# A change to a kernel

A Trainium2 kernel in raw Bass. Each change is traced through the code before it is run; then its result is given, and at the end why.

## The inputs

From the reference program:

~~~python
kernel_name = 'mk_flamingo_gated_d2_seqx_r4_7be636'
~~~

The reference program's inputs, by name, type and shape:

~~~text
x: float32 [16, 112, 256]
ctx_1024: float32 [16, 375, 256]
mask_BxS2_ik0: int32 [16, 375]
g_xattn: float32 [2]
g_ffn: float32 [2]
L0_xattn_ln_t_g: float32 [256]
L0_xattn_ln_t_b: float32 [256]
L0_xattn_ln_a_g: float32 [256]
L0_xattn_ln_a_b: float32 [256]
L0_xattn_Wq: float32 [256, 256]
L0_xattn_bq: float32 [256]
L0_xattn_Wk: float32 [256, 256]
L0_xattn_bk: float32 [256]
L0_xattn_Wv: float32 [256, 256]
L0_xattn_bv: float32 [256]
L0_xattn_ln_p_g: float32 [256]
L0_xattn_ln_p_b: float32 [256]
L0_ffn_router_DE: float32 [256, 8]
L0_ffn_w1_eDF: float32 [8, 256, 704]
L0_ffn_w3_eDF: float32 [8, 256, 704]
L0_ffn_w2_eFD: float32 [8, 704, 256]
L0_ffn_ws1_DF: float32 [256, 704]
L0_ffn_ws3_DF: float32 [256, 704]
L0_ffn_ws2_FD: float32 [704, 256]
L1_xattn_w1_w: float32 [256, 256]
L1_xattn_w1_b: float32 [256]
L1_xattn_w2_w: float32 [256, 512]
L1_xattn_w2_b: float32 [256]
L1_ffn_Wr: float32 [256, 8]
L1_ffn_rb: float32 [8]
L1_ffn_W1: float32 [8, 256, 512]
L1_ffn_W2: float32 [8, 512, 256]
L1_ffn_W3: float32 [8, 256, 512]
L1_ffn_Ws1: float32 [256, 512]
L1_ffn_Ws2: float32 [512, 256]
L1_ffn_Ws3: float32 [256, 512]
~~~

## The kernel

This version passes the check below. Parts that the changes do not touch are left out, as marked.

~~~python
from contextlib import ExitStack
import concourse.bass as bass
from concourse import mybir
F32 = mybir.dt.float32
I32 = mybir.dt.int32
ACT = mybir.ActivationFunctionType
ALU = mybir.AluOpType
AX_X = mybir.AxisListType.X
P = 128
NB, T, S, D = 16, 112, 375, 256
KD = D // P
SJ = 3
SR = S // SJ
SPLIT = 112
# ... lines 15 to 20 stand in the diff
EPS = 1e-5
BIG = 3.0e38
GT = 4
GN = GT * T
FIRST, LAST = -4, NB + 5
VECTORS, SMALL = 6, 11
class Layer:
    def __init__(self, n, F, K):
        self.n, self.F, self.K = n, F, K
        self.FC = -(-F // P)
        self.tiles = NB * T * K // P + E - 1
        self.halves = -(-F // 512)
        self.FH = F // self.halves
        self.early = NB // GT - n
        self.lag = 1 - n
        self.loop_hi = 4 + (self.tiles - 4) // 4 * 4
    def rows(self, c):
        return min(P, self.F - c * P)
LAYERS = (Layer(0, 704, 1), Layer(1, 512, 2))
class Arena:
    def __init__(self, *parts):
        self.parts = [[t, a, b] for t, a, b in parts]
    def take(self, *shape):
        n = 1
        for s in shape:
            n *= s
        for part in self.parts:
            t, a, b = part
            if a + n <= b:
                part[1] = a + n
                v = t[:, a:a + n]
                if len(shape) == 2:
                    v = v.rearrange("p (a b) -> p a b", a=shape[0])
                if len(shape) == 3:
                    v = v.rearrange("p (a b c) -> p a b c", a=shape[0], b=shape[1])
                if len(shape) == 4:
                    v = v.rearrange("p (a b c d) -> p a b c d", a=shape[0], b=shape[1], c=shape[2])
                return v
        raise ValueError("arena is full")
class Count:
    def __init__(self, sem, start=0):
        self.sem, self.start = sem, start
    def at(self, value):
        return value + self.start if self.start else value
class Steps:
    def __init__(self, count):
        self.sem, self.n, self.base = count.sem if count else None, 0, 0
# ... lines 68 to 80 left out
def tile_of(t, b):
    return t[0:T, bass.ds(b, 1), :].rearrange("p a d -> p (a d)")
def flamingo(nc, x, ctx, mask, g_xattn, g_ffn, ln_t_g, ln_t_b, ln_a_g, ln_a_b, Wq, bq, Wk, bk, Wv, bv, ln_p_g,
# ... lines 84 to 89 left out
    with stack:
# ... lines 91 to 97 left out
        xn_rows = [nc.dram_tensor(f"xn_rows{l.n}", [NB, T, D], F32, kind="Internal").ap() for l in LAYERS]
        WCOLS = LAYERS[0].F * 4 * E + LAYERS[0].FC * D * E
        W = sb("expert_weights", WCOLS)
        xs_t = sb("x_stream", NB * D)
        xnT_t = sb("xn_turned", KD * NB * T)
        R = sb("work", 7936)
        KT = sb("layer_constants", 1792)
        fixed = sb("fixed", 800)
        ints = sb("ints", 160, I32)
        ps = stack.enter_context(nc.psum_tensor("ps", [P, 8, 512], F32))
        xs = xs_t[:, :].rearrange("p (b d) -> p b d", b=NB)
        xnT = xnT_t[:, :].rearrange("p (k n) -> p k n", k=KD)
        def expert_views(l):
            n13 = E * 4 * l.F
            gu = W[:, 0:n13].rearrange("p (e m k f) -> p e m k f", e=E, m=2, k=KD)
            back = W[:, n13:n13 + E * l.FC * D].rearrange("p (e c d) -> p e c d", e=E, c=l.FC)
# ... lines 114 to 120 left out
        ones = f.take(P)
        before = f.take(T)
# ... lines 123 to 127 left out
        gates_raw, tanh_g = f.take(4), f.take(4)
# ... lines 129 to 144 left out
        def one_layer(kind, name, l):
            return Count(sem(f"{kind}{l.n}_{name}"))
# ... lines 147 to 150 left out
        A, B = [], []
        for l in LAYERS:
# ... lines 153 to 227 left out
            a.xnT_ready = both_layers("a_xnT_ready", l, NB)
# ... lines 229 to 234 left out
            A.append(a)
            m = Ffn()
            if l.n == 0:
# ... lines 238 to 250 stand in the diff
            m.tab = sar.take(NB * l.K, (2 - l.n) * l.tiles)
            m.oht = m.tab[:, :, 0:l.tiles] if l.n == 0 else sar.take(NB * l.K, l.tiles)
            early = m.ohc.rearrange("p n c -> p (n c)")
            (m.sel, m.eq, m.oh0, m.oh1, m.both, m.acc, m.acc2, m.tot, m.rank) = (
                early[:, j * NB * E:(j + 1) * NB * E].rearrange("p (b e) -> p b e", e=E) for j in range(9))
# ... lines 256 to 269 left out
            m.dest = sar.take(NB * l.K)
            m.rev_i, m.thr_i, m.tile_i, m.dest_i = (sar.take(n).bitcast(I32) for n in (E, 14, l.tiles, NB * l.K))
# ... lines 272 to 278 stand in the diff
                g4 = rar.take(4, D)
                m.g = [g4[:, u] for u in range(4)]
            m.gT = rar.take(2, KD, P)
            m.silu = rar.take(l.F)
            m.mid = rar.take(l.F)
            m.midT = rar.take(l.FC, P)
            m.yo = rar.take(2, D)
            m.weights_in = one_layer("f", "weights_in", l)
            m.shared_in = one_layer("f", "shared_in", l)
            m.iota_done = one_layer("f", "iota_done", l)
            m.up_copied = one_layer("f", "up_copied", l)
            m.disp_sel = one_layer("f", "disp_sel", l)
            m.ranks_read = one_layer("f", "ranks_read", l)
            m.disp_pe = one_layer("f", "disp_pe", l)
# ... lines 293 to 345 left out
        def load_expert(eng, l, e4, s):
            g_w, u_w, b_w = expert_w[l.n]
            gu = W[:, 0:E * 4 * l.F].rearrange("p (q f) -> p q f", f=l.F)
            q = l.FC * D // 4
            back = W[:, E * 4 * l.F:E * (4 * l.F + l.FC * D)]
            for m_, w in ((0, g_w), (1, u_w)):
                src = w.rearrange("e d f -> (e d) f")[bass.ds(e4 * (D // 4), D), :].rearrange("(k p) f -> p k f", p=P)
                eng.dma_start(gu[:, bass.ds(e4 + 2 * m_, 2)], src).then_inc(s.sem, 16)
            full = l.F // P
            rows = b_w.rearrange("e f d -> (e f) d")
            eng.dma_start(back[:, bass.ds(e4 * q, full * D)].rearrange("p (c d) -> p c d", d=D),
                          rows[bass.ds(e4 * (l.F // 4), full * P), :].rearrange("(c p) d -> p c d", p=P)
                          ).then_inc(s.sem, 16)
            if full < l.FC:
                r = l.rows(full)
                eng.dma_start(back[0:r, bass.ds(e4 * q + full * D, D)], rows[bass.ds(e4 * (l.F // 4) + full * P, r), :]
                              ).then_inc(s.sem, 16)
        DMAS = [3 + (l.F % P > 0) for l in LAYERS]
        def attention_left(eng, l):
            a = A[l.n]
            eng.wait_ge(a.final_read.sem, a.final_read.at(NB))
            eng.wait_ge(a.logits_ready.sem, a.logits_ready.at(NB))
            eng.wait_ge(a.xnT_ready.sem, a.xnT_ready.at(NB))
            if l.n == 0:
                eng.wait_ge(a.x_done.sem, a.x_done.at(NB))
            eng.wait_ge(a.xb_ready.sem, a.xb_ready.at(NB))
            for s in (a.rows_out0, a.rows_out1):
                eng.wait_ge(s.sem, s.at(16 * NB // 2))
# ... lines 374 to 376 left out
        def run_tiles(eng, l, body, first):
            for i in range(first, l.tiles + 1):
                body(i, i % 4)
        def load_shared(eng, l):
            a, m = A[l.n], B[l.n]
            g_w, u_w, b_w = shared_w[l.n]
            if l.n == 0:
                eng.wait_ge(a.normed.sem, a.normed.at(NB))
            for k_, w in ((0, g_w), (1, u_w)):
                eng.dma_start(m.ws_gu[:, k_], w.rearrange("(k p) f -> p k f", p=P)).then_inc(m.shared_in.sem, 16)
            if l.n == 0:
                eng.wait_ge(a.scores_done.sem, a.scores_done.at(NB))
            full = l.F // P
            eng.dma_start(m.ws_back[:, 0:full], b_w[0:full * P].rearrange("(c p) d -> p c d", p=P)
                          ).then_inc(m.shared_in.sem, 16)
            if full < l.FC:
                eng.dma_start(m.ws_back[0:l.rows(full), full], b_w[full * P:l.F]).then_inc(m.shared_in.sem, 16)
        block = stack.enter_context(nc.Block())
        @block.sync
        def _(sp):
            a = a0 = A[0]
            def x_load(lo, hi):
                sp.dma_start(xs[0:T, lo:hi], x[lo:hi].rearrange("b t d -> t b d")).then_inc(x_in[hi.bit_length() - 2], 16)
            def ctx_load(l, b):
                if not has(b):
                    return
                a = A[l.n]
# ... lines 404 to 411 left out
                rows = ctx[b].rearrange("(p j) d -> p (j d)", j=SJ)
                flat = dst.rearrange("p j d -> p (j d)")
                sp.dma_start(flat[0:SPLIT], rows[0:SPLIT]).then_inc(landed.sem, 16)
                sp.dma_start(flat[SPLIT:SR], rows[SPLIT:SR]).then_inc(landed.sem, 16)
# ... lines 416 to 462 left out
            def experts(l):
# ... lines 464 to 468 left out
                sp.wait_ge(m.shared_done.sem, m.shared_done.at(l.early))
# ... lines 470 to 486 left out
            def back(j, u):
                if due(j - 3):
                    sp.wait_ge(m.fin_ready.sem, m.fin_ready.at(j - 3))
                src = yg[1][0:2 * NB * T, :].rearrange("(k n) d -> n k d", k=2)[bass.ds(j * T, T)]
                sp.dma_start(m.fin[0:T, u], src).then_inc(fin_in[u].sem, 16)
            def store(j, u):
                sp.wait_ge(m.fin_ready.sem, m.fin_ready.at(j + 1))
                sp.dma_start(out[bass.ds(j, 1)].rearrange("a t d -> t (a d)"), tile_of(xs, j)).then_inc(m.out_done.sem, 16)
# ... lines 495 to 504 left out
        def _(act):
# ... lines 506 to 508 left out
            def setup(l):
                a = A[l.n]
                if l.n == 0:
# ... lines 512 to 515 left out
                    nc.scalar.copy(a.WqT, ps[:, 0, :].rearrange("p (k d) -> p k d", k=KD)).then_inc(a.setup_act.sem, 1)
                    nc.scalar.copy(a.WkT, ps[:, 1, :].rearrange("p (k d) -> p k d", k=KD)).then_inc(a.setup_act.sem, 1)
# ... lines 518 to 528 left out
                    nc.scalar.copy(c0[0:T], ps[0:T, 3, 4:5]).then_inc(a.setup_act.sem, 1)
                    act.wait_ge(small_in, 16 * SMALL)
                    nc.scalar.activation(tanh_g, gates_raw, ACT.Tanh).then_inc(tanh_ready, 1)
                else:
                    act.wait_ge(a.setup_pe.sem, a.setup_pe.at(1))
                    nc.scalar.copy(a.w1T, ps[:, 0, :].rearrange("p (k d) -> p k d", k=KD)).then_inc(a.setup_act.sem, 1)
# ... lines 535 to 537 left out
            def attention(l):
                a = A[l.n]
                def body(i, u):
# ... lines 541 to 552 left out
                    if has(b):
# ... lines 554 to 556 left out
                        nc.scalar.copy(xnT[:, :, b * T:(b + 1) * T],
                                       ps[:, 2, KD * T:2 * KD * T].rearrange("p (k t) -> p k t", k=KD)
                                       ).then_inc(a.xnT_ready.sem, 1)
                    b, v = i + 2, (u + 2) % 4
                    if has(b):
                        if due(b - 1):
                            act.wait_ge(a.scores_done.sem, a.scores_done.at(b - 1))
                        nc.scalar.copy(a.kT[:, v % 2], ps[:, 0:KD, 0:S]).then_inc(a.kT_ready.sem, 1)
# ... lines 565 to 601 left out
                    if has(b):
# ... lines 603 to 605 left out
                        nc.scalar.copy(a.pT[0:SR], ps[0:SR, 5, 0:SJ * T].rearrange("p (j t) -> p j t", j=SJ)
                                       ).then_inc(a.pT_ready.sem, 1)
                    b = i - 5 - l.lag
                    if has(b):
                        act.wait_ge(a.router_done.sem, a.router_done.at(b + 1))
                        nc.scalar.activation(tile_of(logits, b), ps[0:T, 3, 264:264 + E], ACT.Copy,
                                             scale=1.0 if l.n == 0 else SCALE).then_inc(a.logits_ready.sem, 1)
                    b, v = i + 2, (u + 2) % 4
                    if has(b):
# ... lines 615 to 619 left out
                                                       scale=ga_c[:, k:k + 1] if l.n == 0 else 1.0)
                        if l.n == 0:
# ... lines 622 to 628 stand in the diff
                nc.scalar.activation(token_w[0:T].rearrange("p b k -> p k b")[:, 0:l.K], m.lw[0:T, 0:l.K], ACT.Sigmoid
                                     ).then_inc(m.gate_ready.sem, 1)
            def shared(l, late=False):
                a, m = A[l.n], B[l.n]
                def group(g):
                    for c in range(l.FC):
                        n = g * l.FC + c
                        r = l.rows(c)
# ... lines 637 to 656 stand in the diff
            def routed(l):
                m = B[l.n]
                C1 = 4
                def turn(i, u):
                    if has(i, l.tiles):
                        act.wait_ge(m.gturn_done.sem, m.gturn_done.at(i + 1))
                        nc.scalar.copy(m.gT[:, u % 2], ps[:, 4, 0:KD * P].rearrange("p (k t) -> p k t", k=KD)
                                       ).then_inc(m.gT_ready.sem, 1)
                def body(i, u):
                    if has(i, l.tiles):
                        for h in range(l.halves):
# ... lines 668 to 671 left out
                            if l.n == 0 and h == 0 and isinstance(i, int) and i == 0:
# ... lines 673 to 689 left out
            act.wait_ge(B[0].rout_done.sem, B[0].rout_done.at(LAYERS[0].tiles))
# ... lines 691 to 697 left out
        def _(pe):
            mm = nc.tensor.matmul
# ... lines 700 to 757 left out
            def attention(l):
                a = A[l.n]
                def body(i, u):
                    b, v = i, u
                    if has(b):
# ... lines 763 to 765 left out
                        pe.wait_ge(a.kT_ready.sem, a.kT_ready.at(b + 1))
# ... lines 767 to 776 left out
                    if due(upto(b, NB)):
                        pe.wait_ge(a.xnT_ready.sem, a.xnT_ready.at(upto(b, NB)))
# ... lines 779 to 785 left out
                    if has(b):
# ... lines 787 to 795 left out
                        if due(b):
                            pe.wait_ge(a.kT_ready.sem, a.kT_ready.at(b))
# ... lines 798 to 829 left out
                    if has(b):
                        pe.wait_ge(a.xnT_ready.sem, a.xnT_ready.at(b + 1))
# ... lines 832 to 836 left out
                    if has(b):
# ... lines 838 to 848 left out
                        for h in range(KD):
                            for k in range(KD):
                                ins = mm(ps[:, 3, h * T:(h + 1) * T], w[:, k, h * P:(h + 1) * P], a.tT[:, k],
                                         start=(k == 0), stop=(k == KD - 1))
                        if l.n == 0:
                            for k in range(KD):
                                ins = mm(ps[0:T, 3, 256:257], a.tT[:, k], wqbk[:, k:k + 1], start=(k == 0),
# ... lines 856 to 858 left out
                    if has(b):
                        pe.wait_ge(a.probs_ready.sem, a.probs_ready.at(b + 1))
                        if due(b):
                            pe.wait_ge(a.pT_ready.sem, a.pT_ready.at(b))
                        for j in range(SJ):
# ... lines 864 to 876 stand in the diff
                n, cols = NB * l.K, (2 - l.n) * l.tiles
                for j in range(n):
                    ins = mm(ps[:, 2, 0:cols], m.ohc[0:T, j], m.tab[0:T, j], start=(j == 0), stop=(j == n - 1))
                ins.then_inc(m.tab_done.sem, 1)
            def shared(l, late=False):
                a, m = A[l.n], B[l.n]
                if late:
# ... lines 884 to 888 left out
                else:
                    pe.wait_ge(a.logits_ready.sem, a.logits_ready.at(NB))
                    pe.wait_ge(a.crossT_ready.sem, a.crossT_ready.at(NB))
                    pe.wait_ge(a.final_read.sem, a.final_read.at(NB))
                    pe.wait_ge(m.shared_in.sem, m.shared_in.at(16 * DMAS[l.n]))
# ... lines 894 to 902 stand in the diff
                        ins = mm(ps[0:T, 4 + j, 0:D], m.midT_s[0:r, c, j * T:(j + 1) * T], m.ws_back[0:r, c],
                                 start=(c == 0), stop=(c == l.FC - 1))
                    if c == l.FC - 1:
                        ins.then_inc(m.shared_done.sem, 1)
                def group(g):
                    for c in range(l.FC):
                        n = g * l.FC + c
                        r = l.rows(c)
                        for half, up_bank, free, done in ((0, c % 2, m.silu_ready, m.gate_done),
                                                          (1, 2 + c % 2, m.mid_ready, m.up_done)):
                            if due(n - 1):
# ... lines 914 to 931 stand in the diff
                else:
                    group(NB // GT - 1)
            def routed(l):
                m = B[l.n]
                g_in = (m.g_in0, m.g_in1, m.g_in2, m.g_in3)
                pe.wait_ge(m.weights_in.sem, m.weights_in.at(16 * DMAS[l.n] * (E - 1 + l.n)))
                if l.n == 0:
                    pe.wait_ge(m.late_in.sem, m.late_in.at(16 * DMAS[0]))
                pe.wait_ge(m.shared_read.sem, m.shared_read.at(GT * l.early))
                C1 = 4
                def turn(i, u):
                    if has(i, l.tiles):
                        u = u % 4
                        pe.wait_ge(g_in[u].sem, g_in[u].at(16 * (i // 4 + 1)
                                                      if isinstance(i, int) else 4 * (i - u) + 16))
# ... lines 947 to 951 left out
                def body(i, u):
                    turn(i + 1, u + 1)
                    if has(i, l.tiles):
                        e = pe.value_load(tile_expert[0:1, bass.ds(i, 1)], min_val=0, max_val=E - 1)
                        pe.wait_ge(m.gT_ready.sem, m.gT_ready.at(i + 1))
                        for half, free, done in ((0, m.rsilu_ready, m.rgate_done), (1, m.rmid_ready, m.rup_done)):
                            for h in range(l.halves):
# ... lines 959 to 965 left out
                                ins.then_inc(done.sem, 1)
# ... lines 967 to 998 left out
        def _(dve):
# ... lines 1000 to 1007 left out
            def weights_before(a):
# ... lines 1009 to 1011 left out
                v_.tensor_tensor(bq_c, bq_c, ps[:, 4, 0:2], ALU.add).then_inc(bias_own, 1)
                v_.tensor_tensor(bk_c, bk_c, ps[:, 4, 2:4], ALU.add).then_inc(bias_own, 1)
# ... lines 1014 to 1018 left out
            def weights_after(a):
# ... lines 1020 to 1022 left out
                v_.tensor_scalar(a.bp, a.bp, tanh_g[:, 0:1], None, ALU.mult).then_inc(a.setup_dve.sem, 1)
# ... lines 1024 to 1030 left out
            def attention(l):
# ... lines 1032 to 1035 left out
                def body(i, u):
# ... lines 1037 to 1043 left out
                    def newton(n):
# ... lines 1045 to 1052 left out
                        else:
                            v_.scalar_tensor_tensor(rstd[:, w1, :] if n == 5 else guess, newt, ROOT[n // 3][1], guess,
                                                    ALU.add, ALU.mult).then_inc(chain.sem, chain.one())
                    newton(0)
                    b, v = i, u
                    if has(b):
# ... lines 1059 to 1061 left out
                        else:
                            mask_in = (a.mask_in0, a.mask_in1)[v % 2]
                            dve.wait_ge(mask_in.sem, mask_in.at(16 * (b // 2 + 1) if isinstance(b, int)
# ... lines 1065 to 1068 left out
                            v_.tensor_tensor_reduce(a.probs[0:T], ps[0:T, 4, 0:S], a.mask_add[0:T, v % 2],
                                                    1.0, -BIG, ALU.add, ALU.max, smax[0:T]).then_inc(own.sem, own.one())
                    newton(1)
                    if has(b) and l.n == 0:
                        dve.wait_ge(own.sem, own.total())
                        v_.scalar_tensor_tensor(smax[0:T], smax[0:T], cq[0:T, v:v + 1], cq[0:T, v:v + 1],
                                                ALU.add, ALU.subtract).then_inc(own.sem, own.one())
# ... lines 1076 to 1081 left out
                    if has(b) and l.n == 1:
                        y_in = a.y_in[b % YR]
                        dve.wait_ge(y_in.sem, y_in.at(16 * (b // YR + 1)))
                        v_.scalar_tensor_tensor(tile_of(xs, b), a.y[0:T, b % YR], tanh_g[0:T, 2:3],
                                                tile_of(xs, b), ALU.mult, ALU.add).then_inc(a.x2_done.sem, 1)
# ... lines 1087 to 1093 left out
                    if has(b):
# ... lines 1095 to 1099 left out
                        v_.bn_stats(bn[0:T, 5], tile_of(xs, b)).then_inc(own.sem, own.one())
# ... lines 1101 to 1139 left out
                    if has(b):
# ... lines 1141 to 1143 left out
                        v_.bn_stats(bn[0:T, 4], tile_of(xs, b)).then_inc(own.sem, own.one())
# ... lines 1145 to 1152 left out
                    if l.n == 0:
                        v_.tensor_scalar(uvar[:, 0:5], mv[:, w, 0:5, 1], EPS, None, ALU.add
                                         ).then_inc(own.sem, own.one())
                        v_.tensor_scalar(uvar[:, 5:6], mv[:, w, 5:6, 1], 1.0 + EPS, EPS * EPS, ALU.mult,
                                         ALU.add).then_inc(own.sem, own.one())
                    else:
                        v_.tensor_scalar(uvar, mv[:, w, :, 1], EPS, None, ALU.add).then_inc(own.sem, own.one())
                    dve.wait_ge(own.sem, own.total())
                    v_.tensor_scalar(guess.bitcast(I32), uvar.bitcast(I32), -0.5, float(0x5f1ffff9), ALU.mult,
                                     ALU.add).then_inc(chain.sem, chain.one())
                def final(b, v):
                    dve.wait_ge(a.final_done.sem, a.final_done.at(b + 1))
                    dve.wait_ge(own.sem, own.total())
                    if l.n == 0:
                        if due(b - 1):
                            dve.wait_ge(a.x_done.sem, a.x_done.at(b - 1))
                        v_.scalar_tensor_tensor(a.cross[0:T, v % 2], ps[0:T, 7, 0:D], rinv[0:T, v:v + 1],
                                                a.vbias[0:T], ALU.mult, ALU.add).then_inc(a.final_read.sem, 1)
                    else:
# ... lines 1172 to 1175 left out
                        v_.scalar_tensor_tensor(tile_of(xs, b), ps[0:T, 7, 0:D], rinv[0:T, v:v + 1],
                                                tile_of(xs, b), ALU.mult, ALU.add).then_inc(a.final_read.sem, 1)
                def tail(i, u):
                    b = i + 2
                    if l.n == 1 and has(b):
                        dve.wait_ge(a.xpart_done.sem, a.xpart_done.at(b + 1))
                        dve.wait_ge(a.xb_ready.sem, a.xb_ready.at(b + 1))
# ... lines 1183 to 1188 stand in the diff
                dve.wait_ge(m.iota_done.sem, m.iota_done.at(6))
                attention_left(dve, l)
# ... lines 1191 to 1197 left out
                (v_.tensor_tensor(m.sel[0:T], logits[0:T], over_b(rb_bc[0:T]), ALU.add) if l.n else
                v_.tensor_copy(m.sel[0:T], logits[0:T])).then_inc(own.sem, own.one())
                dve.wait_ge(own.sem, own.total())
                for k in range(l.K):
                    oh = (m.oh0, m.oh1)[k]
                    v_.tensor_reduce(m.mx[0:T], m.sel[0:T], AX_X, ALU.max).then_inc(own.sem, own.one())
# ... lines 1204 to 1218 left out
                    v_.tensor_reduce(m.lk[0:T, k], m.acc[0:T], AX_X, ALU.add).then_inc(own.sem, own.one())
# ... lines 1220 to 1223 left out
                else:
                    v_.tensor_tensor(m.both[0:T], m.oh0[0:T], m.oh1[0:T], ALU.add).then_inc(m.disp_sel.sem, 1)
# ... lines 1226 to 1229 left out
                v_.tensor_copy(m.dest[0:T], m.dest_i[0:T]).then_inc(own.sem, own.one())
                v_.tensor_copy(m.padf, m.pad_i).then_inc(own.sem, own.one())
# ... lines 1232 to 1240 stand in the diff
                dve.wait_ge(own.sem, own.total())
                src, dst = m.acc, m.acc2
                d = 1
                while d < NB:
                    v_.tensor_copy(dst[0:T, 0:d], src[0:T, 0:d]).then_inc(own.sem, own.one())
                    v_.tensor_tensor(dst[0:T, d:NB], src[0:T, d:NB], src[0:T, 0:NB - d], ALU.add
                                       ).then_inc(own.sem, own.one())
# ... lines 1248 to 1253 stand in the diff
                dve.wait_ge(own.sem, own.total())
                v_.tensor_reduce(m.ntile[0:T], m.cmp[0:T], AX_X, ALU.add).then_inc(own.sem, own.one())
# ... lines 1256 to 1260 left out
                while d < E:
                    v_.tensor_copy(c2[0:T, 0:d], c1[0:T, 0:d]).then_inc(own.sem, own.one())
                    v_.tensor_tensor(c2[0:T, d:E], c1[0:T, d:E], c1[0:T, 0:E - d], ALU.add).then_inc(own.sem, own.one())
# ... lines 1264 to 1270 left out
                v_.tensor_tensor(dst[0:T], src[0:T], tot, ALU.subtract).then_inc(own.sem, own.one())
                dve.wait_ge(own.sem, own.total())
                v_.tensor_tensor(src[0:T], dst[0:T], m.rank[0:T], ALU.add).then_inc(own.sem, own.one())
                dve.wait_ge(own.sem, own.total())
                v_.tensor_tensor(dst[0:T], src[0:T], over_b(c2[0:T]), ALU.add).then_inc(own.sem, own.one())
# ... lines 1276 to 1287 left out
                v_.tensor_reduce(m.texp[0:T], m.tcmp[0:T], AX_X, ALU.add).then_inc(own.sem, own.one())
# ... lines 1289 to 1296 left out
                v_.tensor_scalar(m.padz[0:T], m.tile_no[0:T], 1.0, float(P), ALU.add, ALU.mult).then_inc(own.sem, own.one())
# ... lines 1298 to 1301 left out
                v_.tensor_reduce(m.tlf[0:T], m.oht[0:T], AX_X, ALU.add).then_inc(own.sem, own.one())
# ... lines 1303 to 1320 left out
            def slots(l):
# ... lines 1322 to 1327 left out
                if l.n == 0:
                    v_.tensor_scalar(slot_token[:, 0:l.tiles], found, -1.0, 0.0, ALU.add, ALU.max
                                     ).then_inc(own.sem, own.one())
                    v_.tensor_copy(m.gslot, ps[:, 2, l.tiles:2 * l.tiles]).then_inc(own.sem, own.one())
                else:
                    v_.tensor_scalar(m.slotf, found, -1.0, 0.0, ALU.add, ALU.max).then_inc(own.sem, own.one())
                dve.wait_ge(own.sem, own.total())
                if l.n == 1:
# ... lines 1336 to 1338 left out
                    v_.tensor_tensor(slot_token[:, 0:l.tiles], m.slotf, m.second, ALU.add).then_inc(own.sem, own.one())
                v_.scalar_tensor_tensor(slot_dest[:, 0:l.tiles], found, -1.0, m.padz, ALU.add, ALU.add
                                        ).then_inc(m.tab_read.sem, 1)
                dve.wait_ge(own.sem, own.total())
                dve.wait_ge(m.tab_read.sem, m.tab_read.at(1))
# ... lines 1344 to 1350 stand in the diff
                        r = l.rows(c)
                        dve.wait_ge(m.silu_ready.sem, m.silu_ready.at(n + 1))
# ... lines 1353 to 1375 stand in the diff
                    if has(i, l.tiles):
                        u = u % 4
                        dve.wait_ge(m.rout_done.sem, m.rout_done.at(i + 1))
                        if not isinstance(i, int) or i >= 2:
                            yscat = (m.yscat0, m.yscat1, m.yscat2, m.yscat3)[(u - 2) % 4]
                            j = i - 2
                            dve.wait_ge(yscat.sem, yscat.at(16 * (j // 4 + 1)
                                                          if isinstance(j, int) else 4 * (j - (u - 2) % 4) + 16))
# ... lines 1384 to 1419 left out
            v_.tensor_scalar(token_w[0:T], token_w[0:T], tanh_g[0:T, 3:4], None, ALU.mult).then_inc(own.sem, own.one())
            dve.wait_ge(own.sem, own.total())
            fin_in = (m.fin_in0, m.fin_in1, m.fin_in2, m.fin_in3)
            def add(j, u):
                dve.wait_ge(fin_in[u].sem, fin_in[u].at(16 * (j // 4 + 1) if isinstance(j, int) else 4 * (j - u) + 16))
                xt = tile_of(xs, j)
# ... lines 1426 to 1438 left out
            dve.wait_ge(m.shared_read.sem, m.shared_read.at(NB))
# ... lines 1440 to 1442 left out
        def _(pool):
            g_ = nc.gpsimd
            g_.memset(ident, 0.0).then_inc(ident_ready, 1)
            g_.memset(ones, 1.0).then_inc(ident_ready, 1)
# ... lines 1447 to 1464 left out
            def attention(l):
                a = A[l.n]
                def body(i, u):
                    b = i - 3
                    if l.n == 0 and has(b):
# ... lines 1470 to 1472 left out
                        g_.tensor_scalar(a.cross[0:T, w1], a.cross[0:T, w1], mv[0:T, w1, 3, 0:1], rstd[0:T, w1, 3:4],
                                         ALU.subtract, ALU.mult).then_inc(a.cross_scaled.sem, 1)
                        pool.wait_ge(a.cross_scaled.sem, a.cross_scaled.at(2 * b + 1))
                        g_.tensor_tensor(a.cross[0:T, w1], a.cross[0:T, w1], a.gp[0:T], ALU.mult
                                         ).then_inc(a.cross_scaled.sem, 1)
                        pool.wait_ge(a.cross_scaled.sem, a.cross_scaled.at(2 * b + 2))
                        g_.tensor_tensor(tile_of(xs, b), tile_of(xs, b), a.cross[0:T, w1], ALU.add
                                         ).then_inc(a.x_done.sem, 1)
                    b = i + 3
                    if has(b):
                        offset = a.bp if l.n == 0 else a.b2
                        if l.n == 0 and isinstance(b, int) and b == 0:
                            pool.wait_ge(a.setup_dve.sem, a.setup_dve.at(2))
# ... lines 1486 to 1500 stand in the diff
                g_.iota(m.rev_i, pattern=[[-1, E]], base=E, channel_multiplier=0).then_inc(m.iota_done.sem, 1)
                g_.iota(m.thr_i, pattern=[[P, 14]], base=0, channel_multiplier=0).then_inc(m.iota_done.sem, 1)
                g_.iota(m.tile_i, pattern=[[1, l.tiles]], base=0, channel_multiplier=0).then_inc(m.iota_done.sem, 1)
                g_.iota(m.dest_i, pattern=[[T, NB], [NB * T, l.K]], base=1, channel_multiplier=1
                        ).then_inc(m.iota_done.sem, 1)
# ... lines 1506 to 1513 stand in the diff
                yscat = (m.yscat0, m.yscat1, m.yscat2, m.yscat3)
                g_in = (m.g_in0, m.g_in1, m.g_in2, m.g_in3)
                rows = xn_rows[l.n].rearrange("b t d -> (b t) d")
                def gather(i):
# ... lines 1518 to 1522 left out
                    g_.indirect_dma_start(out=m.g[i % 4], out_offset=None, in_=rows,
# ... lines 1524 to 1527 left out
                for i in range(l.tiles):
# ... lines 1529 to 1531 left out
                    g_.indirect_dma_start(out=yg[l.n][:, :],
                                          out_offset=bass.IndirectOffsetOnAxis(ap=slot_dest[:, i:i + 1], axis=0),
                                          in_=m.yo[:, i % 2], in_offset=None).then_inc(yscat[i % 4].sem, 16)
            for l in LAYERS:
                if l.n == 1:
                    a = A[1]
                    pool.wait_ge(B[0].shared_done.sem, B[0].shared_done.at(NB // GT))
# ... lines 1539 to 1541 left out
                    g_.tensor_scalar(a.b2, a.b2, tanh_g[:, 1:2], None, ALU.mult).then_inc(a.setup_dve.sem, 1)
                    pool.wait_ge(a.setup_dve.sem, a.setup_dve.at(1))
# ... lines 1544 to 1550 stand in the diff
        'L0_ffn_w3_eDF', 'L0_ffn_w2_eFD', 'L0_ffn_ws1_DF', 'L0_ffn_ws3_DF', 'L0_ffn_ws2_FD', 'L1_xattn_w1_w',
        'L1_xattn_w1_b', 'L1_xattn_w2_w', 'L1_xattn_w2_b', 'L1_ffn_Wr', 'L1_ffn_rb', 'L1_ffn_W1', 'L1_ffn_W2',
# ... lines 1553 to 1572 left out
~~~

## The check

Each version is built for the chip and then run in the instruction-level simulator with its race detector on. The run must end, and the outputs must be finite and agree with the reference within bounds. A version can fail by a data race, a semaphore race, a deadlock, NaN or inf, wrong values, a read of memory that it has not written, or a refusal by the build. The simulator fills memory that was never written with NaN and refuses most reads of bytes that still belong to an earlier tile. The race detector takes semaphore waits and drains, with what follows from them, as order. Queue order serves between TensorE's matmuls and transposes, except in the row-tile case below; on another engine it does not order a compute instruction's write after an earlier compute instruction's read, whatever the distance. It also counts as data races, when nothing orders them, two engines on one PSUM bank and 32-partition quadrant, reads included; two matmuls from different row tiles of one tiling mode into one bank and quadrant; and two Pool instructions in which different Q7 cores both read or both write the same 16 partitions, the cores being counted from each operand's start partition. A wait on an engine's compute instruction covers its earlier compute instructions. Most reads of SBUF or PSUM bytes last written under another tensor's name are refused, padding included.

## Change 1, to the kernel above

~~~diff
--- before.py
+++ after.py
@@ -15,6 +15,7 @@
 KV1 = 8
 YR = 4
 LOADS = ({3: 0, 6: 1, 9: 2, 12: 3}, {0: 0, 2: 1, 5: 2, 7: 3, 9: 4, 11: 5, 13: 6, 15: 7})
+DRAIN = NB - 1
 ROOT = ((0.703952253, 0.703952253 * 2.38924456), (0.5 * (1.0 + 3.2e-7), 1.5 * (1.0 + 3.2e-7)))
 E = 8
 SCALE = D ** -0.5
@@ -238,13 +239,14 @@
                 m.midT_s = Arena((R, 0, 2688)).take(l.FC, GN)
                 m.ws_gu = Arena((R, 3072, 5888)).take(2, KD, l.F)
                 m.ws_back = Arena((R, 6400, 7936)).take(l.FC, D)
-                m.silu_s = Arena((KT, 0, 1024)).take(2, GN)
+                m.silu_s = [KT[:, 0:GN], R[:, 5888:5888 + GN]]
             else:
                 far = Arena((W, used1 + 4096, WCOLS))
                 m.ws_gu = far.take(2, KD, l.F)
                 m.ws_back = far.take(l.FC, D)
                 m.midT_s = far.take(l.FC, GN)
-                m.silu_s = far.take(2, GN)
+                silu2 = far.take(2, GN)
+                m.silu_s = [silu2[:, 0], silu2[:, 1]]
                 m.fin = R[:, 1024:3072].rearrange("p (a b c) -> p a b c", a=4, b=2)
             sar = Arena(*spare[0]) if l.n == 0 else Arena((R, 0, 7936), (W, used1, used1 + 4096))
             m.ohc = sar.take(NB * l.K, P)
@@ -272,7 +274,7 @@
             m.col_i = m.tcmp.rearrange("p a b -> p (a b)")[:, 0:P].bitcast(I32)
             if l.n == 0:
                 rar = Arena((R, 0, 2688), (R, 3072, 5888))
-                m.g = [R[:, 2688:2944], R[:, 5888:6144], R[:, 6144:6400], KT[:, 1024:1280]]
+                m.g = [R[:, 2688:2944], KT[:, 448:704], KT[:, 704:960], KT[:, 1024:1280]]
                 m.gslot = R[:, 2944:2944 + l.tiles]
             else:
                 rar = Arena((R, 0, 7936))
@@ -622,7 +624,20 @@
                             ins = nc.scalar.activation(cq[0:T, v:v + 1], ps[0:T, 3, 256:257], ACT.Identity,
                                                        bias=c0[0:T])
                         ins.then_inc(a.q_ready.sem, 1)
+                    if 0 <= i - DRAIN < l.FC:
+                        first_chunk(l, i - DRAIN)
                 loop(l, body)
+            def first_chunk(l, c):
+                m = B[l.n]
+                r = l.rows(c)
+                act.wait_ge(m.gate_done.sem, m.gate_done.at(c + 1))
+                if c > 1:
+                    act.wait_ge(m.mid_ready.sem, m.mid_ready.at(c - 1))
+                nc.scalar.activation(m.silu_s[c % 2][0:r], ps[0:r, 0, 0:GN], ACT.Silu).then_inc(m.silu_ready.sem, 1)
+                act.wait_ge(m.up_done.sem, m.up_done.at(c + 1))
+                nc.scalar.copy(m.midT_s[0:r, c], ps[0:r, 1, 0:GN]).then_inc(m.up_copied.sem, 1)
+                if l.n == 0 and c in (1, 3, 5):
+                    load_expert(act, l, 4 * (4 + c // 2), m.weights_in)
             def gates(l):
                 m = B[l.n]
                 act.wait_ge(m.lk_ready.sem, m.lk_ready.at(1))
@@ -637,20 +652,17 @@
                         act.wait_ge(m.gate_done.sem, m.gate_done.at(n + 1))
                         if due(n - 1):
                             act.wait_ge(m.mid_ready.sem, m.mid_ready.at(n - 1))
-                        nc.scalar.activation(m.silu_s[0:r, c % 2], ps[0:r, c % 2, 0:GN], ACT.Silu
+                        nc.scalar.activation(m.silu_s[c % 2][0:r], ps[0:r, c % 2, 0:GN], ACT.Silu
                                              ).then_inc(m.silu_ready.sem, 1)
-                        if g < 2 or late:
+                        if g == 1 or late:
                             act.wait_ge(m.up_done.sem, m.up_done.at(n + 1))
                             nc.scalar.copy(m.midT_s[0:r, c], ps[0:r, 2 + c % 2, 0:GN]).then_inc(m.up_copied.sem, 1)
-                        if l.n == 0 and g == 0 and c in (1, 3, 5):
-                            load_expert(act, l, 4 * (4 + c // 2), m.weights_in)
                 if late:
                     act.wait_ge(m.shared_done.sem, m.shared_done.at(l.early))
                     group(NB // GT - 1)
                     return
                 act.wait_ge(a.cross_done.sem, a.cross_done.at(NB))
                 act.wait_ge(a.final_done.sem, a.final_done.at(NB))
-                group(0)
                 gates(l)
                 for g in range(1, l.early):
                     group(g)
@@ -864,13 +876,30 @@
                             ins = nc.tensor.transpose(ps[0:SR, 5, j * T:(j + 1) * T],
                                                       a.probs[0:T, j * SR:(j + 1) * SR], ident[0:T, 0:T])
                         ins.then_inc(a.pT_done.sem, 1)
+                    if 0 <= i - DRAIN < l.FC:
+                        first_chunk(l, i - DRAIN)
                 loop(l, body)
+            def first_chunk(l, c):
+                a, m = A[l.n], B[l.n]
+                r = l.rows(c)
+                if c == 0:
+                    pe.wait_ge(m.shared_in.sem, m.shared_in.at(32))
+                    pe.wait_ge(a.kT_ready.sem, a.kT_ready.at(NB))
+                    pe.wait_ge(a.xnT_ready.sem, a.xnT_ready.at(GT))
+                else:
+                    pe.wait_ge(m.silu_ready.sem, m.silu_ready.at(c))
+                    pe.wait_ge(m.up_copied.sem, m.up_copied.at(c))
+                for half, done in ((0, m.gate_done), (1, m.up_done)):
+                    for k in range(KD):
+                        ins = mm(ps[0:r, half, 0:GN], m.ws_gu[:, half, k, c * P:c * P + r], xnT[:, k, 0:GN],
+                                 start=(k == 0), stop=(k == KD - 1))
+                    ins.then_inc(done.sem, 1)
             def ranks(l):
                 m = B[l.n]
                 pe.wait_ge(m.disp_sel.sem, m.disp_sel.at(1))
                 sel = m.both[0:T].rearrange("p b e -> p (b e)")
-                mm(ps[0:T, 4, 0:NB * E], before[0:T], sel, start=True, stop=True)
-                mm(ps[0:T, 5, 0:NB * E], ones[0:T, 0:T], sel, start=True, stop=True).then_inc(m.disp_pe.sem, 1)
+                mm(ps[0:T, 2, 0:NB * E], before[0:T], sel, start=True, stop=True)
+                mm(ps[0:T, 3, 0:NB * E], ones[0:T, 0:T], sel, start=True, stop=True).then_inc(m.disp_pe.sem, 1)
             def table(l):
                 m = B[l.n]
                 pe.wait_ge(m.tab_ready.sem, m.tab_ready.at(1))
@@ -894,9 +923,7 @@
                     pe.wait_ge(a.xnT_ready.sem, a.xnT_ready.at(NB))
                 def back(g, c):
                     pe.wait_ge(m.mid_ready.sem, m.mid_ready.at(g * l.FC + c + 1))
-                    if c == 0 and isinstance(g, int) and g == 0:
-                        pe.wait_ge(m.ranks_read.sem, m.ranks_read.at(2))
-                    elif c == 0:
+                    if c == 0 and g:
                         pe.wait_ge(m.shared_read.sem, m.shared_read.at(g * GT))
                     r = l.rows(c)
                     for j in range(GT):
@@ -914,18 +941,25 @@
                                 pe.wait_ge(free.sem, free.at(n - 1))
                             if g == 2 and c == 0 and half == 1:
                                 pe.wait_ge(m.tab_read.sem, m.tab_read.at(1))
+                            if g == 1 and c == 0:
+                                pe.wait_ge(m.silu_ready.sem, m.silu_ready.at(n))
+                                pe.wait_ge(m.up_copied.sem, m.up_copied.at(n))
+                                if half:
+                                    pe.wait_ge(m.ranks_read.sem, m.ranks_read.at(2))
                             pe.nop(nofuse=True)
                             for k in range(KD):
                                 ins = mm(ps[0:r, up_bank, 0:GN], m.ws_gu[:, half, k, c * P:c * P + r],
                                          xnT[:, k, bass.ds(g * GN, GN)], start=(k == 0), stop=(k == KD - 1))
                             ins.then_inc(done.sem, 1)
-                        if isinstance(g, int) and g == 0 and c == 1:
-                            ranks(l)
                         if c:
                             back(g, c - 1)
                     back(g, l.FC - 1)
                 if not late:
-                    for g in range(l.early):
+                    for c in range(l.FC):
+                        back(0, c)
+                        if c == 2:
+                            ranks(l)
+                    for g in range(1, l.early):
                         group(g)
                         if g == 1:
                             table(l)
@@ -1183,6 +1217,14 @@
                         v_.scalar_tensor_tensor(tile_of(xs, b), ps[0:T, 7, D:2 * D], tanh_a, tile_of(xs, b), ALU.mult,
                                                 ALU.add).then_inc(a.xpart_read.sem, 1)
                 loop(l, body)
+            def results(l, g):
+                m = B[l.n]
+                tanh_f = tanh_g[0:T, 2 + l.n:3 + l.n]
+                dve.wait_ge(m.shared_done.sem, m.shared_done.at(g + 1))
+                for j in range(GT):
+                    xt = tile_of(xs, g * GT + j)
+                    v_.scalar_tensor_tensor(xt, ps[0:T, 4 + j, 0:D], tanh_f, xt, ALU.mult, ALU.add
+                                            ).then_inc(m.shared_read.sem, 1)
             def dispatch(l):
                 a, m = A[l.n], B[l.n]
                 own = Steps(m.own_dve)
@@ -1232,9 +1274,9 @@
                 v_.tensor_copy(m.colf[0:T], m.col_i[0:T]).then_inc(own.sem, own.one())
                 dve.wait_ge(m.disp_pe.sem, m.disp_pe.at(1))
                 tot = m.tot[0:T]
-                v_.tensor_copy(tot, ps[0:T, 5, 0:NB * E].rearrange("p (b e) -> p b e", b=NB)
+                v_.tensor_copy(tot, ps[0:T, 3, 0:NB * E].rearrange("p (b e) -> p b e", b=NB)
                                ).then_inc(m.ranks_read.sem, 1)
-                v_.tensor_copy(m.rank[0:T], ps[0:T, 4, 0:NB * E].rearrange("p (b e) -> p b e", b=NB)
+                v_.tensor_copy(m.rank[0:T], ps[0:T, 2, 0:NB * E].rearrange("p (b e) -> p b e", b=NB)
                                ).then_inc(m.ranks_read.sem, 1)
                 dve.wait_ge(m.ranks_read.sem, m.ranks_read.at(2))
                 v_.tensor_copy(m.acc[0:T], tot).then_inc(own.sem, own.one())
@@ -1248,6 +1290,7 @@
                     dve.wait_ge(own.sem, own.total())
                     src, dst = dst, src
                     d *= 2
+                results(l, 0)
                 count = src[0:T, NB - 1].unsqueeze(2).to_broadcast([T, E, 14])
                 v_.tensor_tensor(m.cmp[0:T], count, m.thr[0:T].unsqueeze(1).to_broadcast([T, E, 14]),
                                  ALU.is_gt).then_inc(own.sem, own.one())
@@ -1344,7 +1387,6 @@
                 dve.nop(nofuse=True).then_inc(m.slots_ready.sem, 1)
             def shared(l, late=False):
                 m = B[l.n]
-                tanh_f = tanh_g[0:T, 2 + l.n:3 + l.n]
                 def middles(g):
                     for c in range(l.FC):
                         n = g * l.FC + c
@@ -1353,23 +1395,16 @@
                         dve.wait_ge(m.up_done.sem, m.up_done.at(n + 1))
                         if c == 0:
                             dve.wait_ge(m.shared_done.sem, m.shared_done.at(g))
-                        v_.tensor_tensor(m.midT_s[0:r, c], m.silu_s[0:r, c % 2], ps[0:r, 2 + c % 2, 0:GN], ALU.mult
+                        v_.tensor_tensor(m.midT_s[0:r, c], m.silu_s[c % 2][0:r], ps[0:r, 2 + c % 2, 0:GN], ALU.mult
                                          ).then_inc(m.mid_ready.sem, 1)
-                def results(g):
-                    dve.wait_ge(m.shared_done.sem, m.shared_done.at(g + 1))
-                    for j in range(GT):
-                        xt = tile_of(xs, g * GT + j)
-                        v_.scalar_tensor_tensor(xt, ps[0:T, 4 + j, 0:D], tanh_f, xt, ALU.mult, ALU.add
-                                                ).then_inc(m.shared_read.sem, 1)
                 if late:
-                    results(NB // GT - 1)
+                    results(l, NB // GT - 1)
                     return
-                results(0)
                 slots(l)
-                results(1)
+                results(l, 1)
                 for g in range(2, l.early):
                     middles(g)
-                    results(g)
+                    results(l, g)
             def routed(l):
                 m = B[l.n]
                 def out(i, u):
@@ -1486,15 +1521,16 @@
                         pool.wait_ge(a.xt_ready.sem, a.xt_ready.at(b + 1))
                         g_.tensor_tensor(tile_of(xs, b), tile_of(xs, b), offset[0:T], ALU.add
                                          ).then_inc(a.xb_ready.sem, 1)
+                    if 0 <= i - DRAIN < l.FC:
+                        middle(l, 0, i - DRAIN, 0)
                 loop(l, body)
-            def shared_middles(l, g, copied):
+            def middle(l, g, c, copied):
                 m = B[l.n]
-                for c in range(l.FC):
-                    r = l.rows(c)
-                    pool.wait_ge(m.silu_ready.sem, m.silu_ready.at(g * l.FC + c + 1))
-                    pool.wait_ge(m.up_copied.sem, m.up_copied.at(copied + c + 1))
-                    g_.tensor_tensor(m.midT_s[0:r, c], m.silu_s[0:r, c % 2], m.midT_s[0:r, c], ALU.mult
-                                     ).then_inc(m.mid_ready.sem, 1)
+                r = l.rows(c)
+                pool.wait_ge(m.silu_ready.sem, m.silu_ready.at(g * l.FC + c + 1))
+                pool.wait_ge(m.up_copied.sem, m.up_copied.at(copied + c + 1))
+                g_.tensor_tensor(m.midT_s[0:r, c], m.silu_s[c % 2][0:r], m.midT_s[0:r, c], ALU.mult
+                                 ).then_inc(m.mid_ready.sem, 1)
             def dispatch(l):
                 a, m = A[l.n], B[l.n]
                 attention_left(pool, l)
@@ -1506,8 +1542,8 @@
                 g_.iota(m.pad_i, pattern=[[P, l.tiles]], base=NB * T * l.K + 1, channel_multiplier=1
                         ).then_inc(m.iota_done.sem, 1)
                 g_.iota(m.col_i, pattern=[[1, P]], base=0, channel_multiplier=0).then_inc(m.iota_done.sem, 1)
-                for g in range(2):
-                    shared_middles(l, g, g * l.FC)
+                for c in range(l.FC):
+                    middle(l, 1, c, l.FC)
                 pool.wait_ge(m.slots_ready.sem, m.slots_ready.at(1))
             def routed(l):
                 m = B[l.n]
@@ -1544,7 +1580,8 @@
                 attention(l)
                 dispatch(l)
                 routed(l)
-            shared_middles(LAYERS[1], NB // GT - 1, 2 * LAYERS[1].FC)
+            for c in range(LAYERS[1].FC):
+                middle(LAYERS[1], NB // GT - 1, c, 2 * LAYERS[1].FC)
 _INS = ['x', 'ctx_1024', 'mask_BxS2_ik0', 'g_xattn', 'g_ffn', 'L0_xattn_ln_t_g', 'L0_xattn_ln_t_b',
         'L0_xattn_ln_a_g', 'L0_xattn_ln_a_b', 'L0_xattn_Wq', 'L0_xattn_bq', 'L0_xattn_Wk', 'L0_xattn_bk',
         'L0_xattn_Wv', 'L0_xattn_bv', 'L0_xattn_ln_p_g', 'L0_xattn_ln_p_b', 'L0_ffn_router_DE', 'L0_ffn_w1_eDF',
~~~

### Trace

1. Hunks in order.
 - Constant `DRAIN = NB - 1` = 15.
 - Layer 0 `silu_s` becomes `KT[:, 0:GN]` and `R[:, 5888:6336]`. Layer 1 keeps its place as two slices.
 - Layer 0 `m.g[1]`, `m.g[2]` move from R 5888:6400 to KT 448:960.
 - ACT: `first_chunk` inside the attention loop (silu from bank 0, copy of up from bank 1, expert loads). `group(0)` is dropped.
 - PE: `first_chunk` in the loop (banks 0, 1; waits on `shared_in`, `kT_ready`, `xnT_ready`, `silu_ready`, `up_copied`). `ranks` goes to banks 2, 3. `back(0, c)` comes after attention, and group 1 gets entry waits.
 - DVE: `results` is lifted out, group 0's call moves into `dispatch`, and the rank reads come from banks 2, 3.
 - Pool: `middle` per chunk, with group 0 inside the loop.

2. Trip count. Layer 0 has F = 704, FC = 6, so chunks run at i = 15..20. Layer 1 has FC = 4, so i = 15..18. Layer 0's logits use `b = i - 5 - l.lag` = i - 6, so batch 15 needs i = 21. The passing loop must reach 21, and all chunks get a turn.

3. Do banks 0 and 1 come free? ACT copies `ps[:, 0:KD, 0:S]` for `b = i + 2`, so the last copy is at i = 13. PE at c = 0 executes `pe.wait_ge(a.kT_ready.sem, a.kT_ready.at(NB))`, which closes the kT use. Other users of those banks in the late attention steps, if any, stand in left-out lines.

4. Chunk handshake, layer 0.
 - c = 0: PE raises gate_done 1 and up_done 1. ACT waits for 1, raises silu_ready 1, then up_copied 1. Pool waits for 1 and 1, then raises mid_ready 1.
 - c = 1: PE waits silu_ready 1 and up_copied 1 before it rewrites banks 0 and 1.
 - c = 2: ACT waits `mid_ready.at(c - 1)` = 1 before reusing `silu_s[0]`.
 - c = 5: ACT waits mid_ready 4, and silu_ready and up_copied end at 6.
 No cycle appears within these: each engine's chunk c depends only on chunk c or earlier elsewhere.

5. Group 1 entry: n = 6. PE waits silu_ready 6 and up_copied 6, so bank 0 and bank 1 readers are done. For half 1, bank 2 waits `ranks_read.at(2)`, covering both DVE copies from banks 2 and 3. Bank 3 at c = 1 follows in PE order. ACT's condition `g == 1 or late` gives up_copied 7..12, and Pool's `middle(l, 1, c, l.FC)` waits 6 + c + 1 = 7..12. Layer 1's late group uses `2 * LAYERS[1].FC` = 8, and its copies give 9..12. The counts agree.

6. `back(0, c)` writes banks 4..7 and has lost the `ranks_read` wait. Ranks no longer use 4 and 5, so nothing of ranks remains to guard. Before it PE waits `final_read` NB, `crossT_ready` NB and `logits_ready` NB. DVE's `results(l, 0)` waits shared_done 1, which PE raises after `ranks` (issued after c == 2). DVE has already consumed `disp_pe` by then, so there is no circle.

7. The new weight wait. PE at c = 0: `pe.wait_ge(m.shared_in.sem, m.shared_in.at(32))`. Who raises `shared_in`? `load_shared` issues two DMAs for `m.ws_gu[:, k_]`, each `.then_inc(m.shared_in.sem, 16)`. It then issues the `ws_back` DMAs with `.then_inc(m.shared_in.sem, 16)` on the same semaphore: two for layer 0 (704 is not a multiple of 128), one for layer 1. Totals are 64 and 48, matching `16 * DMAS[l.n]`. The former wait asked for the whole total, while the new one asks for the first half or two thirds.

8. Can the back-weight DMAs be in flight while PE waits for 32? Layer 0 issues them after `scores_done.at(NB)`. That count belongs to the scores of batch 15, produced in PE's body with `b, v = i, u` at i = 15, ahead of `first_chunk(l, 0)` at the end of the same body. So the increment that releases `ws_back` precedes the shared_in wait. The issuing queue never waits for the `ws_gu` DMAs to land before issuing the others. Layer 1 has neither wait between them, so all three go out back to back.

9. Does queue order save it? The Trainium skill's DMA page says completion is not FIFO per issuing engine. It also says that with two DMAs in flight on one semaphore, a wait meant for the earlier one can be filled by the later one's engine completions. Here `ws_back`'s early engine completions can help bring the count to 32 with the up weights still landing, so the matmul could read a partly filled `m.ws_gu[:, 1]`. The wait can be met by different increments. That is a semaphore race in both layers, and no line in the printed code orders it away.

10. Do other waits on DMA counts have this shape? `weights_in` is awaited at its total for seven experts while the eighth has its own `late_in`. `small_in` is awaited at `16 * SMALL`. Gathers, scatters, masks and final loads rotate semaphores per slot. The new 32 stands out as a partial count with later increments outstanding.

11. Could a hang come first? PE now needs `shared_in` at i = 15. `normed` NB must then be reached without PE steps past 15, and the loader must not sit behind later attention work. Where `load_shared` is called and what raises `normed` are left out. Waiting `normed` ahead of `scores_done` suggests an early event, though that is not proof.

12. New memory during the drain. ACT writes `midT_s` (R 0:2688), KT 0:448 and R 5888:6336 while attention still runs. The attention arenas are in left-out lines, so possible overlap with live buffers stays open. `m.g[1]` and `m.g[2]` in KT 448:960 do not meet `silu_s[0]`. Whether layer 1's constants arrive there before layer 0's gathers end is also left out.

13. Operands: the Pool product reads and writes SBUF only, ACT reads PSUM and writes SBUF, and matmul N = 448 fits one bank. All are legal.

14. Weighing. The partial wait at 32 on a semaphore shared with unordered later DMAs is shown by printed lines, and no schedule removes it. The arena overlaps and the hang rest on unseen lines. The forecast is that the race detector reports the `shared_in` wait as a semaphore race.

Verdict before the run: it fails with a semaphore race (chance of passing: 9 in 100).

### Result

The version failed with a semaphore race.

~~~text
SemaphoreRace: PE (I-2727) waits for semaphore $143 f0_shared_in >= 32, which can be met by SP (I-137) (incremented it to 16), SP (I-138) (incremented it to 32) and also by SP (I-140) (incremented it to 48), SP (I-141) (incremented it to 64): on hardware the wait may pass after either.
~~~

## Trying a fix

Steps 7 and 9 found it: PE's `f0_shared_in >= 32` counts SP's I-137 and I-138, yet I-140 and I-141, the `ws_back` loads, can fill it. Those loads must follow the first two; one wait in `load_shared` mends both layers and keeps the early start.

~~~diff
--- before.py
+++ after.py
@@ -390,4 +390,5 @@
                 eng.wait_ge(a.scores_done.sem, a.scores_done.at(NB))
             full = l.F // P
+            eng.wait_ge(m.shared_in.sem, m.shared_in.at(32))
             eng.dma_start(m.ws_back[:, 0:full], b_w[0:full * P].rearrange("(c p) d -> p c d", p=P)
                           ).then_inc(m.shared_in.sem, 16)
~~~

The issuing queue now sees both `ws_gu` increments before it issues either `ws_back` load, so 32 can only mean the gate and up weights. The new wait hangs on no other engine, since both DMAs are already issued, and the totals 64 and 48 stay. The risk is a fault hidden so far: `midT_s`, `silu_s` or the moved `m.g` buffers may overlap live attention or layer 1 data in left-out lines. A pass is somewhat likelier than not. Chance of passing: 66 in 100.

The patched version passed the check.

The run confirms that the patched version passes the check; it was not run on a chip. The patch cures the fault in `load_shared` for both layers, though no run tested layer 1's race alone. It gives up the overlap of the `ws_back` loads with the `ws_gu` loads, and holds back whatever stands behind the wait in the issuing queue. A second semaphore for `ws_back`, awaited before `back`, would keep that overlap.

## Why change 1 failed

The deciding rule is on the Trainium skill's DMA page: completion is not FIFO per issuing engine, and DMAs in flight on one semaphore can fill an earlier one's count. Before the change PE waited for the full total, `16 * DMAS[l.n]`, which no mixture can reach early. By the same page the partial wait could pass early on a chip as well. It was not run there.

The trace in hindsight. Steps 7 to 9 decided it. Step 10 is false in "at its total for seven experts": the wait is `16 * DMAS[l.n] * (E - 1 + l.n)`, seven in layer 0 but eight in layer 1 (16 × 3 × 8 = 384), and `late_in` is awaited for layer 0 alone. Step 9's "in both layers" is likely: the message names f0 only. Step 8 relied on left-out lines for `scores_done`. Steps 11 and 12 left a hang through `normed` and buffer overlaps open; the patched version keeps those lines and passes, so the check finds neither.

To carry over. When a change waits for part of a DMA semaphore's total, list every DMA that increments it: unless the later ones are ordered after the wait or after the increments that it counts, give the partial count its own semaphore or wait for the total.
